# A change to a kernel

A Trainium2 kernel in Tile for eight cores. Each change is traced through the code before it is run; then its result is given, and at the end why.

## The inputs

From the reference program:

~~~python
kernel_name = 'mk_cond_resid_d2_seqx_r4_da0455'
~~~

The reference program's inputs, by name, type and shape, before any split over the cores:

~~~text
x: bfloat16 [2, 1024, 256]
cond_1024: bfloat16 [2, 256]
L0_cond_Wx: bfloat16 [256, 1024]
L0_cond_Wh: bfloat16 [256, 1024]
L0_cond_b: bfloat16 [1024]
L1_cond_W_router: bfloat16 [8, 512]
L1_cond_router_bias: bfloat16 [8]
L1_cond_s_w1: bfloat16 [2, 512, 256]
L1_cond_s_w3: bfloat16 [2, 512, 256]
L1_cond_s_w2: bfloat16 [2, 256, 512]
L1_cond_r_w1: bfloat16 [8, 256, 256]
L1_cond_r_w2: bfloat16 [8, 256, 256]
~~~

## The kernel

This version passes the check below.

~~~python
import numpy as np
import concourse.bass as bass
from concourse import mybir
from concourse.masks import make_identity
AF = mybir.ActivationFunctionType
OP = mybir.AluOpType
F32 = mybir.dt.float32
BF = mybir.dt.bfloat16
K = 6
LOW = 5
W = 20
NBS = (84, 64, 64, 64)
STARTS = (0, 84, 148, 212)
NBLK = 4
NT = 276
NEG = -29952.0
SETTLED = 0.01
POOLED = ()
ALL = ("core_a", "core_b", "hbm")
GROUP = [list(range(8))]
def input_shard_spec():
    return {
        "L1_cond_r_w1": (ALL, None, None),
        "L1_cond_r_w2": (ALL, None, None),
        "L1_cond_s_w1": ("core_a", ("core_b", "hbm"), None),
        "L1_cond_s_w3": ("core_a", ("core_b", "hbm"), None),
        "L1_cond_s_w2": ("core_a", None, ("core_b", "hbm")),
    }
def kernel(tc, ins, outs):
    nc = tc.nc
    out = outs[0][:, :, :]
    ins = {k: v[tuple(slice(None) for _ in v.shape)] for k, v in ins.items()}
    x = ins["x"].flatten_outer_dims()
    cond = ins["cond_1024"]
    ET = mybir.EngineType
    spid = nc.sync.partition_id()
    own = nc.s_assert_within(spid * 256, 0, 1792, skip_runtime_bounds_check_because="rank is 0 to 7")
    with (
        tc.sbuf_pool(name="sb", bufs=1) as sb,
        tc.psum_pool(name="ps", bufs=1) as pp,
    ):
        def bank(i, dt=F32):
            return pp.tile([128, 512 if dt == F32 else 1024], dt, name=f"bank{i}", tag=f"p{i}")
        xs = sb.tile([128, 2, 256], BF, name="xs")
        xs2 = sb.tile([W, 256], BF, name="xs2")
        wx = sb.tile([128, 2, 1024], BF, name="wx")
        wh = sb.tile([128, 2, 1024], BF, name="wh")
        cT = sb.tile([128, 2], BF, name="cT")
        wxv = ins["L0_cond_Wx"].rearrange("(k p) m -> p k m", p=128)
        whv = ins["L0_cond_Wh"].rearrange("(k p) m -> p k m", p=128)
        dum = sb.tile([1, 1], F32, name="dum")
        nc.gpsimd.memset(dum[:], 0.0)
        c2 = sb.tile([128, 2, 2], BF, name="c2")
        c2r = sb.tile([2, 256], BF, name="c2r")
        warm = sb.tile([128, 512], BF, name="warm")
        bw = sb.tile([128, 1024], BF, name="bw")
        nc.vector.memset(bw[:], 0.0)
        nc.vector.memset(warm[:], 0.0)
        nc.vector.memset(bw[32:33, 256:512], NEG)
        nc.vector.memset(bw[64:65, 512:768], NEG)
        off = ((spid % 4 + 3) // 4) * W
        row0 = nc.s_assert_within(spid * 256 - off, 0, 1792, skip_runtime_bounds_check_because="rank is 0 to 7")
        with tc.manual_schedule(engines={ET.Activation, ET.SP}):
            nc.scalar.dma_start(out=wx[:, :, 0:640], in_=wxv[:, :, 0:640])
            nc.scalar.dma_start(out=c2r[:], in_=cond)
            nc.sync.dma_start(out=xs[:], in_=x[bass.ds(own, 256), :].rearrange("(t p) d -> p t d", p=128))
            nc.sync.dma_start(out=xs2[:], in_=x[bass.ds(row0, W), :])
            nc.scalar.dma_start(out=bw[0:1, :], in_=ins["L0_cond_b"][None, :])
            nc.scalar.dma_start(out=wx[:, :, 640:1024], in_=wxv[:, :, 640:1024])
            nc.scalar.activation(out=dum[:], in_=dum[:], func=AF.Sigmoid)
            nc.sync.dma_start(out=wh[:], in_=whv)
        vpid = nc.vector.partition_id()
        rw1 = sb.tile([128, 2, 256], BF, name="rw1")
        rw2 = sb.tile([128, 2, 256], BF, name="rw2")
        sw1 = sb.tile([128, 256], BF, name="sw1")
        sw3 = sb.tile([128, 256], BF, name="sw3")
        sw2 = sb.tile([128, 2, 128], BF, name="sw2")
        nc.sync.dma_start(out=rw1[:], in_=ins["L1_cond_r_w1"].rearrange("o (k p) d -> p (o k) d", p=128))
        nc.sync.dma_start(out=rw2[:], in_=ins["L1_cond_r_w2"].rearrange("o (k p) d -> p (o k) d", p=128))
        nc.sync.dma_start(out=sw1[:], in_=ins["L1_cond_s_w1"].flatten_outer_dims())
        nc.sync.dma_start(out=sw3[:], in_=ins["L1_cond_s_w3"].flatten_outer_dims())
        nc.sync.dma_start(out=sw2[:], in_=ins["L1_cond_s_w2"].rearrange("o (k p) h -> p (o k) h", p=128))
        wr = sb.tile([8, 512], BF, name="wr")
        nc.sync.dma_start(out=wr[:], in_=ins["L1_cond_W_router"])
        rb = sb.tile([128, 8], BF, name="rb")
        nc.sync.dma_start(out=rb[:], in_=ins["L1_cond_router_bias"].partition_broadcast(128))
        ident = sb.tile([128, 128], BF, name="ident")
        make_identity(nc, ident[:])
        ident32 = sb.tile([128, 128], F32, name="ident32")
        nc.gpsimd.tensor_copy(out=ident32[:], in_=ident[:])
        pw0 = bank(7)
        for n in (512, 512, 512, 512, 512, 384):
            nc.tensor.matmul(pw0[:, 0:n], lhsT=warm[:, 0:128], rhs=warm[:, 0:n], start=True, stop=True)
        first8 = sb.tile([128, 8], F32, name="first8")
        nc.vector.memset(first8[:], 0.0)
        nc.vector.memset(first8[:, 0:1], 1.0)
        nc.vector.memset(first8[:, 4:5], 1.0)
        rr = [sb.tile([128, 96], BF, name=f"rr{i}") for i in range(2)]
        for i in range(2):
            nc.vector.memset(rr[i][:], 0.0)
            nc.vector.memset(rr[i][0:1, :], 1.0)
        nc.vector.tensor_copy(out=rr[0][32:33, W:W + 1], in_=first8[32:33, bass.ds(vpid, 1)])
        nc.vector.tensor_copy(out=rr[0][64:65, W - 1:W], in_=first8[64:65, bass.ds(vpid, 1)])
        h0T = sb.tile([128, 2], BF, name="h0T")
        order = {ET.PE, ET.Activation, ET.DVE}
        xT = sb.tile([128, 2, NT], BF, name="xT")
        with tc.manual_schedule(engines=order):
            for t in range(2):
                pX = bank(6 + t, BF)
                for k in range(2):
                    nc.tensor.transpose(pX[:, k * 128:(k + 1) * 128], xs[:, t, k * 128:(k + 1) * 128], ident[:])
                dst, src = xT[:, :, W + t * 128:W + (t + 1) * 128], pX[:, 0:256].rearrange("p (k n) -> p k n", k=2)
                if t == 0:
                    nc.vector.tensor_copy(out=dst, in_=src)
                else:
                    for k in range(2):
                        nc.tensor.transpose(pX[:, 256 + 2 * k:258 + 2 * k], c2r[:, k * 128:(k + 1) * 128], ident[:2, :2])
                    nc.scalar.copy(out=dst, in_=src)
                    nc.vector.tensor_copy(out=c2[:].rearrange("p b k -> p k b"), in_=pX[:, 256:260].rearrange("p (k b) -> p k b", k=2))
            nc.vector.tensor_copy(out=cT[:].rearrange("p (o k) -> p o k", o=1), in_=c2[:, bass.ds(vpid // 4, 1), :])
            nc.vector.tensor_scalar(out=h0T[:], in0=cT[:], scalar1=first8[:, bass.ds(vpid, 1)], scalar2=None, op0=OP.mult)
        mine = sb.tile([128, 14 * 128], BF, name="mine")
        every = sb.tile([128, 8, 14 * 128], BF, name="every")
        wrT = sb.tile([128, 4, 8], BF, name="wrT")
        blocks = []
        for k in range(2):
            for j in range(2):
                blocks.append(rw1[:, j, k * 128:(k + 1) * 128])
        for k in range(2):
            for j in range(2):
                blocks.append(rw2[:, j, k * 128:(k + 1) * 128])
        for src in (sw1, sw3):
            for k in range(2):
                blocks.append(src[:, k * 128:(k + 1) * 128])
        for j in range(2):
            blocks.append(sw2[:, j, :])
        def gather():
            pR = bank(6, BF)
            for k in range(4):
                nc.tensor.transpose(pR[:, k * 8:(k + 1) * 8], wr[:, k * 128:(k + 1) * 128], ident[:8, :8])
            nc.vector.tensor_copy(out=wrT[:].rearrange("p a b -> p (a b)"), in_=pR[:, 0:32])
            with tc.collective(replica_groups=GROUP, shared_outs=[every[:]], sems=1) as cc:
                (recv,) = cc.sems
                inc = cc.remote_dma_broadcast_einops(every[:], mine[:], remote_sem=recv, repeat="R p f -> S p R f")
                cc.wait_inc(recv, inc, acquire=[every[:]])
        RUNS = ((0, 4), (4, 7), (7, 9), (9, 12), (12, 14))
        def prep_mm(g):
            pW = bank(7 - g % 2, BF)
            lo, hi = RUNS[g]
            for j in range(lo, hi):
                nc.tensor.transpose(pW[:, (j - lo) * 128:(j - lo + 1) * 128], blocks[j], ident[:])
            return pW
        def prep_copy(g, pW):
            lo, hi = RUNS[g]
            nc.vector.tensor_copy(out=mine[:, lo * 128:hi * 128], in_=pW[:, 0:(hi - lo) * 128])
        pb_ = [bank(i) for i in range(6)]
        place = (pb_[4], pb_[0], 0), (pb_[1], pb_[3], 0), (pb_[5], pb_[2], 0), (pb_[1], pb_[3], 4 * NBS[1])
        def chunk(b, m):
            gi, fo, p0 = place[b]
            return (fo, p0 + (m - 2) * NBS[b]) if 2 <= m < 6 else (gi, p0 + (m - 6 if m > 5 else m + 2) * NBS[b])
        def opens(b, m):
            return m in ((0, 2) if b == 1 else (2, 6)) and b < 3
        hl = [sb.tile([128, 2, NT], BF, name=f"hl{i}") for i in range(2)]
        hb = [sb.tile([128, 2, NT], F32, name=f"hb{i}") for i in range(2)]
        db = [sb.tile([128, 2, NT + 1], BF, name=f"db{i}") for i in range(2)]
        for d in db:
            nc.vector.memset(d[:, :, 0:1], 0.0)
        tl = {}
        for nm, w, lead in (("gi", 2, 0), ("gg", 2, 0), ("fo", 4, 1), ("uu", 2, 1), ("tch", 2, 0)):
            for b in range(NBLK):
                for dt in (BF, F32):
                    tl[nm, b, dt] = sb.tile([128, w, NBS[b] + lead], dt, name=f"{nm}{b}{'l' if dt == BF else 'f'}")
        cb = [sb.tile([128, 2, NBS[b] + 1], F32, name=f"cb{b}") for b in range(NBLK)]
        for dt in (BF, F32):
            for b in range(NBLK):
                nc.gpsimd.memset(tl["fo", b, dt][:, 0:2, 0:1], 0.0)
            nc.gpsimd.memset(tl["uu", 0, dt][:, :, 0:1], 0.0)
        def hist(it):
            return hl[it % 2] if it <= LOW else hb[it % 2]
        def mms(it, b, chs=(6, 7, 0, 1, 2, 3, 4, 5)):
            c0, n = STARTS[b], NBS[b]
            for m in chs:
                pt, p0 = chunk(b, m)
                o_ap = pt[:, p0:p0 + n]
                ms = slice(m * 128, (m + 1) * 128)
                if it == 1:
                    for k in range(2):
                        nc.tensor.matmul(o_ap, lhsT=wx[:, k, ms], rhs=xT[:, k, c0:c0 + n], start=(k == 0 and opens(b, m)), stop=False, skip_group_check=True)
                    nc.tensor.matmul(o_ap, lhsT=bw[:, ms], rhs=rr[min(b, 1)][:, 0:n], start=False, stop=False, skip_group_check=True)
                else:
                    d = db[(it - 1) % 2]
                    for k in range(2):
                        nc.tensor.matmul(o_ap, lhsT=wh[:, k, ms], rhs=d[:, k, c0:c0 + n], start=False, stop=(it == K and k == 1), skip_group_check=True)
        def initial_hidden():
            for m in (6, 7, 0, 1, 2, 3, 4, 5):
                pt, p0 = chunk(0, m)
                for k in range(2):
                    nc.tensor.matmul(pt[:, p0 + W:p0 + W + 1], lhsT=wh[:, k, m * 128:(m + 1) * 128], rhs=h0T[:, k:k + 1], start=False, stop=False, skip_group_check=True)
        def gates_act(it, b):
            n = NBS[b]
            dt = BF if it <= LOW else F32
            gi, gg, fo = (tl[nm, b, dt] for nm in ("gi", "gg", "fo"))
            pg, pf, p0 = place[b]
            if (it, b) == (1, 1):
                nc.scalar.activation(out=gi[:], in_=pg[:, p0 + 2 * n:p0 + 4 * n].rearrange("p (a n) -> p a n", a=2), func=AF.Sigmoid)
                nc.scalar.activation(out=gg[:], in_=pg[:, p0:p0 + 2 * n].rearrange("p (a n) -> p a n", a=2), func=AF.Tanh)
            else:
                nc.scalar.activation(out=gg[:], in_=pg[:, p0:p0 + 2 * n].rearrange("p (a n) -> p a n", a=2), func=AF.Tanh)
                nc.scalar.activation(out=gi[:], in_=pg[:, p0 + 2 * n:p0 + 4 * n].rearrange("p (a n) -> p a n", a=2), func=AF.Sigmoid)
            nc.scalar.activation(out=fo[:, :, 1:], in_=pf[:, p0:p0 + 4 * n].rearrange("p (a n) -> p a n", a=4), func=AF.Sigmoid)
        def update(it, b):
            n = NBS[b]
            dt = BF if it <= LOW else F32
            gi, gg, fo, uu = (tl[nm, b, dt] for nm in ("gi", "gg", "fo", "uu"))
            nc.vector.tensor_tensor(out=uu[:, :, 1:], in0=gi[:], in1=gg[:], op=OP.mult)
        def carry(it, b):
            uu = tl["uu", b, BF if it <= LOW else F32]
            if b > 0:
                nc.gpsimd.tensor_copy(out=uu[:, :, 0:1], in_=cb[b - 1][:, :, NBS[b - 1]:NBS[b - 1] + 1])
        def scan(it, b):
            dt = BF if it <= LOW else F32
            fo, uu = tl["fo", b, dt], tl["uu", b, dt]
            nc.vector.tensor_tensor_scan(out=cb[b][:].rearrange("p a n -> p (a n)"), data0=fo[:, 0:2, :].rearrange("p a n -> p (a n)"), data1=uu[:].rearrange("p a n -> p (a n)"), initial=0.0, op0=OP.mult, op1=OP.add)
        x2 = sb.tile([128, 2, 256], BF, name="x2")
        bk = {}
        def back_act(it, b):
            nc.scalar.activation(out=tl["tch", b, BF if it <= LOW else F32][:], in_=cb[b][:, :, 1:], func=AF.Tanh)
        def hidden(it, b):
            c0, n = STARTS[b], NBS[b]
            dt = BF if it <= LOW else F32
            fo, tch = tl["fo", b, dt], tl["tch", b, dt]
            h = hist(it)[:, :, c0:c0 + n]
            if it == 1:
                dn = db[it % 2][:, :, c0 + 1:c0 + n + 1]
                nc.vector.tensor_tensor(out=dn, in0=fo[:, 2:4, 1:], in1=tch[:], op=OP.mult)
            else:
                nc.vector.tensor_tensor(out=h, in0=fo[:, 2:4, 1:], in1=tch[:], op=OP.mult)
        def delta(it, b):
            c0, n = STARTS[b], NBS[b]
            h = hist(it)[:, :, c0:c0 + n]
            if it == 1:
                return
            if it < K:
                was = hist(it - 1)[:, :, c0:c0 + n] if it > 2 else db[1][:, :, c0 + 1:c0 + n + 1]
                nc.vector.tensor_tensor(out=db[it % 2][:, :, c0 + 1:c0 + n + 1], in0=h, in1=was, op=OP.subtract)
            else:
                lo = max(c0, W)
                src = (xT[:, :, lo:c0 + n], hist(it)[:, :, lo:c0 + n])
                (nc.vector if b else nc.gpsimd).tensor_tensor(out=x2[:, :, lo - W:c0 + n - W], in0=src[0], in1=src[1], op=OP.add)
        slots = [(it, b) for it in range(1, K + 1) for b in range(NBLK)]
        iota = sb.tile([128, 8], F32, name="iota")
        for e in range(8):
            nc.gpsimd.memset(iota[:, e:e + 1], float(e))
        s = sb.tile([128, 2, 8], F32, name="s")
        th = sb.tile([128, 2, 8], F32, name="th")
        gates = sb.tile([128, 2, 8], F32, name="gates")
        hall = sb.tile([128, 2, 8, 128], BF, name="hall")
        fin = [sb.tile([128, 274 - 18 * t], mybir.dt.uint16, name=f"fin{t}") for t in range(2)]
        allf = [sb.tile([128, 8, 274 - 18 * t], mybir.dt.uint16, name=f"allf{t}") for t in range(2)]
        nb = [0]
        def rot():
            b_ = (0, 4, 7, 5, 2, 1, 3, 6)[nb[0] % 8]
            nb[0] += 1
            return bank(b_)
        def first_layer(dst, t, srcs, cols=(0, 128)):
            a, z = cols
            for q, pair in enumerate(srcs):
                for k in range(2):
                    nc.tensor.matmul(dst[:, q * 128 + a:q * 128 + z], lhsT=pair[k], rhs=x2[:, k, t * 128 + a:t * 128 + z], start=(q == 0 and k == 0 and a == 0), stop=(k == 1), skip_group_check=True)
        def shared_mm(t, g, into=None, cols=(0, 128), between=None):
            pa, pb = into or (rot(), rot())
            first_layer(pa, t, [[every[:, r, (8 + k) * 128:(9 + k) * 128] for k in range(2)] for r in range(4 * g, 4 * g + 4)], cols)
            if between:
                between()
            first_layer(pb, t, [[every[:, r, (10 + k) * 128:(11 + k) * 128] for k in range(2)] for r in range(4 * g, 4 * g + 4)], cols)
            return pa, pb
        sls = {}
        def shared_silu(t, g, banks):
            sl = sls[t, g] = sb.tile([128, 512], BF, name=f"sl{t}{g}")
            nc.scalar.activation(out=sl[:], in_=banks[0][:], func=AF.Silu)
        def shared_gate(t, g, banks):
            nc.vector.scalar_tensor_tensor(out=hall[:, t, 4 * g:4 * g + 4, :].rearrange("p a n -> p (a n)"), in0=banks[1][:], scalar=0.125, in1=sls[t, g][:], op0=OP.mult, op1=OP.mult)
        hhi = sb.tile([128, 2, 256], BF, name="hhi")
        hlo = sb.tile([128, 2, 256], BF, name="hlo")
        def router_known(ct, xcols):
            for t in range(2):
                o_ap = bk["r"][:, t * 8:(t + 1) * 8]
                for k in range(2):
                    nc.tensor.matmul(o_ap, lhsT=ct[:, k:k + 1].to_broadcast([128, 128]), rhs=wrT[:, 2 + k, :], start=(t == 0 and k == 0), stop=False, skip_group_check=True)
                for k in range(2):
                    nc.tensor.matmul(o_ap, lhsT=xcols[:, k, t * 128:(t + 1) * 128], rhs=wrT[:, k, :], start=False, stop=False, skip_group_check=True)
        def split(t):
            ts = slice(W + t * 128, W + (t + 1) * 128)
            d = slice(t * 128, (t + 1) * 128)
            nc.gpsimd.tensor_copy(out=hhi[:, :, d], in_=hist(K)[:, :, ts])
            nc.gpsimd.tensor_tensor(out=hlo[:, :, d], in0=hist(K)[:, :, ts], in1=hhi[:, :, d], op=OP.subtract)
        def router(t):
            o_ap = bk["r"][:, t * 8:(t + 1) * 8]
            for i, src in enumerate((hhi, hlo)):
                for k in range(2):
                    nc.tensor.matmul(o_ap, lhsT=src[:, k, t * 128:(t + 1) * 128], rhs=wrT[:, k, :], start=False, stop=(i == 1 and k == 1), skip_group_check=True)
        rb5 = sb.tile([128, 8], F32, name="rb5")
        nc.gpsimd.tensor_scalar(out=rb5[:], in0=rb[:], scalar1=0.5, scalar2=None, op0=OP.add)
        sel, mx, smk, mk, mh = (sb.tile([128, 2, 8], F32, name=nm) for nm in ("sel", "mx", "smk", "mk", "mh"))
        ix = sb.tile([128, 2, 8], mybir.dt.uint32, name="ix")
        ixf = sb.tile([128, 2, 2], F32, name="ixf")
        den, r, ok, half = (sb.tile([128, 2], F32, name=nm) for nm in ("den", "r", "ok", "half"))
        def gate_act():
            nc.scalar.activation(out=th[:].rearrange("p a b -> p (a b)"), in_=bk["r"][:, 0:16], func=AF.Tanh, scale=0.5)
        def gate1():
            v, g = nc.vector, nc.gpsimd
            v.scalar_tensor_tensor(out=sel[:], in0=th[:], scalar=0.5, in1=rb5[:].rearrange("p (o e) -> p o e", o=1).to_broadcast([128, 2, 8]), op0=OP.mult, op1=OP.add)
            g.tensor_scalar(out=s[:], in0=th[:], scalar1=0.5, scalar2=0.5, op0=OP.mult, op1=OP.add)
            for t in range(2):
                v.max(out=mx[:, t, :], in_=sel[:, t, :])
            for t in range(2):
                v.max_index(out=ix[:, t, :], in_max=mx[:, t, :], in_values=sel[:, t, :])
            v.tensor_copy(out=ixf[:], in_=ix[:, :, 0:2])
            for t in range(2):
                v.tensor_scalar(out=mk[:, t, :], in0=iota[:], scalar1=ixf[:, t, 0:1], scalar2=None, op0=OP.is_equal)
            for t in range(2):
                v.scalar_tensor_tensor(out=mk[:, t, :], in0=iota[:], scalar=ixf[:, t, 1:2], in1=mk[:, t, :], op0=OP.is_equal, op1=OP.add)
            v.tensor_tensor(out=smk[:], in0=s[:], in1=mk[:], op=OP.mult)
            v.tensor_reduce(out=den[:], in_=smk[:], axis=mybir.AxisListType.X, op=OP.add)
            v.tensor_scalar(out=r[:], in0=den[:], scalar1=1e-9, scalar2=None, op0=OP.add)
            g.tensor_scalar(out=ok[:], in0=den[:], scalar1=1e-9, scalar2=0.25, op0=OP.is_gt, op1=OP.mult)
            g.tensor_scalar(out=half[:], in0=ok[:], scalar1=-0.5, scalar2=0.125, op0=OP.mult, op1=OP.add)
            g.tensor_tensor(out=mh[:], in0=mk[:], in1=half[:].rearrange("p (t o) -> p t o", o=1).to_broadcast([128, 2, 8]), op=OP.mult)
            v.reciprocal(out=r[:], in_=r[:])
        def gate2():
            v = nc.vector
            v.tensor_tensor(out=r[:], in0=r[:], in1=ok[:], op=OP.mult)
            for t in range(2):
                v.scalar_tensor_tensor(out=gates[:, t, :], in0=smk[:, t, :], scalar=r[:, t:t + 1], in1=mh[:, t, :], op0=OP.mult, op1=OP.add)
        ges = {}
        def routed_mm(t, g):
            ph = rot()
            first_layer(ph, t, [[every[:, e, k * 256 + j * 128:k * 256 + (j + 1) * 128] for k in range(2)] for e in (2 * g, 2 * g + 1) for j in range(2)])
            return ph
        def routed_act(t, g, ph):
            ge = sb.tile([128, 2, 2, 128], BF, name=f"ge{t}{g}")
            nc.scalar.activation(out=ge[:].rearrange("p e j n -> p (e j n)"), in_=ph[:], func=AF.Gelu)
            ges[t, g] = ge
        def routed(t, g):
            routed_act(t, g, routed_mm(t, g))
        def base(t):
            o_ap = rot()[:, 0:256]
            for k in range(2):
                nc.tensor.matmul(o_ap[:, k * 128:(k + 1) * 128], lhsT=x2[:, k, t * 128:(t + 1) * 128], rhs=ident[:], start=(k == 0), stop=False, skip_group_check=True)
            for r in range(8):
                nc.tensor.matmul(o_ap, lhsT=hall[:, t, r, :], rhs=every[:, r, 12 * 128:14 * 128], start=False, stop=(r == 7), skip_group_check=True)
            nc.vector.tensor_tensor(out=fin[t][:, 0:256].bitcast(BF), in0=o_ap, in1=acc[t, "sum"][:], op=OP.add)
        acc = {}
        def weigh(t, e, y):
            ge = gates[:, t, e:e + 1]
            a = acc[t, e] = sb.tile([128, 256], F32, name=f"acc{t}{e}")
            if e < 2:
                nc.scalar.activation(out=a[:], in_=y, func=AF.Copy, scale=ge)
            else:
                eng = nc.gpsimd if (t, e) == POOLED else nc.vector
                eng.scalar_tensor_tensor(out=a[:], in0=y, scalar=ge, in1=acc[t, e - 2][:], op0=OP.mult, op1=OP.add)
        def second_one(t, e, py2, lo):
            for j in range(2):
                nc.tensor.matmul(py2[:, lo:lo + 256], lhsT=ges[t, e // 2][:, e % 2, j, :], rhs=every[:, e, 512 + j * 256:512 + (j + 1) * 256], start=(lo == 0 and j == 0), stop=(j == 1), skip_group_check=True)
        def total(t):
            a = acc[t, "sum"] = sb.tile([128, 256], F32, name=f"sum{t}")
            nc.vector.tensor_tensor(out=a[:], in0=acc[t, 6][:], in1=acc[t, 7][:], op=OP.add)
        def second(t, g):
            py2 = rot()
            for i in range(2):
                second_one(t, 2 * g + i, py2, i * 256)
            for i in range(2):
                weigh(t, 2 * g + i, py2[:, i * 256:(i + 1) * 256])
            if g == 3:
                total(t)
        def single(t, e):
            py = rot()
            second_one(t, e, py, 0)
            weigh(t, e, py[:, 0:256])
        outv = out.flatten_outer_dims().rearrange("(r t p) d -> t p r d", t=2, p=128)
        def finish(t):
            halves = [allf[t][q * 64:(q + 1) * 64] for q in range(2)]
            with tc.collective(replica_groups=GROUP, shared_outs=halves, sems=2) as cc:
                incs = [cc.remote_dma_broadcast_einops(halves[q], fin[t][q * 64:(q + 1) * 64], remote_sem=cc.sems[q], repeat="R p f -> S p R f") for q in range(2)]
                for q in range(2):
                    cc.wait_inc(cc.sems[q], incs[q], acquire=[halves[q]])
            if t == 0:
                store_half(0)
        def store_half(t):
            for q, eng in enumerate((nc.sync, nc.scalar if t else nc.sync)):
                eng.dma_start(out=outv[t][q * 64:(q + 1) * 64], in_=allf[t][q * 64:(q + 1) * 64, :, 0:256].bitcast(BF))
        def moe(banks, first, mid, end0, last, end1):
            if banks is None:
                banks = [shared_mm(0, 0), shared_mm(0, 1)]
            def routers():
                router(0)
                router(1)
            shared_silu(0, 0, banks[0])
            shared_silu(0, 1, banks[1])
            shared_gate(0, 0, banks[0])
            banks.append(shared_mm(1, 0, between=routers))
            gate_act()
            shared_gate(0, 1, banks[1])
            gate1()
            shared_silu(1, 0, banks[2])
            shared_gate(1, 0, banks[2])
            gate2()
            ph = routed_mm(0, 0)
            banks.append(shared_mm(1, 1))
            shared_silu(1, 1, banks[3])
            shared_gate(1, 1, banks[3])
            first()
            routed_act(0, 0, ph)
            mid()
            routed(0, 1)
            routed(0, 2)
            ph3 = routed_mm(0, 3)
            ph = routed_mm(1, 0)
            second(0, 0)
            routed_act(0, 3, ph3)
            second(0, 1)
            routed_act(1, 0, ph)
            routed(1, 1)
            second(0, 2)
            second(0, 3)
            second(1, 0)
            routed(1, 2)
            base(0)
            end0()
            single(1, 2)
            routed(1, 3)
            single(1, 3)
            single(1, 4)
            single(1, 5)
            second(1, 3)
            last()
            base(1)
            end1()
        halo = sb.tile([128, 2, 257], F32, name="halo")
        carried = fin[0][:, 256:274].bitcast(F32)
        def change():
            g = nc.gpsimd
            g.tensor_copy(out=carried[:, 1:3], in_=hist(K)[:, :, W - 1])
            g.tensor_copy(out=carried[:, 3:5], in_=cb[0][:, :, W])
            g.tensor_copy(out=carried[:, 5:7], in_=hist(K)[:, :, NT - 1])
            g.tensor_copy(out=carried[:, 7:9], in_=cb[3][:, :, NBS[3]])
        def last_step():
            nc.vector.tensor_tensor(out=halo[:], in0=hist(K)[:, :, W - 1:NT], in1=hist(K - 1)[:, :, W - 1:NT], op=OP.subtract)
        def largest_step():
            nc.vector.tensor_reduce(out=carried[:, 0:1], in_=halo[:], axis=mybir.AxisListType.XY, op=OP.max, apply_absolute_value=True)
        worst = sb.tile([128, 1], F32, name="worst")
        gaps = sb.tile([128, 32], F32, name="gaps")
        def compare():
            got = allf[0][:, :, 256:274].bitcast(F32)
            four = got.rearrange("p (b r) c -> p b r c", b=2)
            nc.gpsimd.tensor_tensor(out=gaps[:, 0:24].rearrange("p (b r c) -> p b r c", b=2, r=3), in0=four[:, :, 1:4, 1:5], in1=four[:, :, 0:3, 5:9], op=OP.subtract)
            nc.gpsimd.tensor_copy(out=gaps[:, 24:32], in_=got[:, :, 0])
            nc.vector.tensor_reduce(out=worst[:], in_=gaps[:], axis=mybir.AxisListType.X, op=OP.max, apply_absolute_value=True)
        def unsettled():
            pt = bank(4)
            nc.tensor.transpose(pt[0:1, 0:128], worst[:], ident32[:])
            top = sb.tile([1, 1], F32, name="top")
            nc.vector.tensor_reduce(out=top[:], in_=pt[0:1, 0:128], axis=mybir.AxisListType.X, op=OP.max)
            return top
        def sequential():
            wh32 = sb.tile([128, 2, 1024], F32, name="wh32")
            nc.vector.tensor_copy(out=wh32[:], in_=wh[:])
            xa = sb.tile([128, 2, 2048], BF, name="xa")
            hs = sb.tile([128, 2, 2048], F32, name="hs")
            for j in range(16):
                xf = sb.tile([128, 256], BF, name=f"xf{j % 2}")
                nc.sync.dma_start(out=xf[:], in_=x[j * 128:(j + 1) * 128, :])
                pX = bank(6, BF)
                for k in range(2):
                    nc.tensor.transpose(pX[:, k * 128:(k + 1) * 128], xf[:, k * 128:(k + 1) * 128], ident[:])
                nc.vector.tensor_copy(out=xa[:, :, j * 128:(j + 1) * 128], in_=pX[:, 0:256].rearrange("p (k n) -> p k n", k=2))
            h = sb.tile([128, 2, 2], F32, name="h_now")
            c = sb.tile([128, 2, 2], F32, name="c_now")
            nc.vector.tensor_copy(out=h[:].rearrange("p k b -> p b k"), in_=c2[:])
            nc.vector.memset(c[:], 0.0)
            xb = sb.tile([128, 2, 2, 8], BF, name="xb")
            h8 = sb.tile([128, 2, 2, 8], F32, name="h8")
            sg = sb.tile([128, 6, 2], F32, name="sg")
            tg = sb.tile([128, 2, 2], F32, name="tg")
            ug = sb.tile([128, 2, 2], F32, name="ug")
            xav = xa[:].rearrange("p k (b t) -> p k b t", b=2)
            hsv = hs[:].rearrange("p k (b t) -> p k b t", b=2)
            with tc.For_i(0, 128, 1) as iv:
                for b in range(2):
                    nc.vector.tensor_copy(out=xb[:, :, b, :], in_=xav[:, :, b, bass.ds(iv * 8, 8)])
                pa = bank(0)
                for m in range(8):
                    ms = slice(m * 128, (m + 1) * 128)
                    o_ap = pa[:, m * 16:(m + 1) * 16]
                    for k in range(2):
                        nc.tensor.matmul(o_ap, lhsT=wx[:, k, ms], rhs=xb[:, k].rearrange("p b t -> p (b t)"), start=(m == 0 and k == 0), stop=False, skip_group_check=True)
                    nc.tensor.matmul(o_ap, lhsT=bw[0:1, ms], rhs=rr[1][0:1, 0:16], start=False, stop=False, skip_group_check=True)
                pav = pa[:, 0:128].rearrange("p (m b t) -> p m b t", m=8, b=2)
                for t in range(8):
                    for m in range(8):
                        for k in range(2):
                            nc.tensor.matmul(pav[:, m, :, t], lhsT=wh32[:, k, m * 128:(m + 1) * 128], rhs=h[:, k, :], start=False, stop=(k == 1), skip_group_check=True)
                    nc.scalar.activation(out=sg[:], in_=pav[:, 0:6, :, t], func=AF.Sigmoid)
                    nc.scalar.activation(out=tg[:], in_=pav[:, 6:8, :, t], func=AF.Tanh)
                    nc.vector.tensor_tensor(out=ug[:], in0=sg[:, 0:2, :], in1=tg[:], op=OP.mult)
                    nc.vector.tensor_tensor(out=c[:], in0=c[:], in1=sg[:, 2:4, :], op=OP.mult)
                    nc.vector.tensor_tensor(out=c[:], in0=c[:], in1=ug[:], op=OP.add)
                    nc.scalar.activation(out=tg[:], in_=c[:], func=AF.Tanh)
                    nc.vector.tensor_tensor(out=h[:], in0=sg[:, 4:6, :], in1=tg[:], op=OP.mult)
                    nc.vector.tensor_copy(out=h8[:, :, :, t], in_=h[:])
                for b in range(2):
                    nc.vector.tensor_copy(out=hsv[:, :, b, bass.ds(iv * 8, 8)], in_=h8[:, :, b, :])
            rows = out.flatten_outer_dims()
            ct = sb.tile([128, 2], BF, name="ct")
            xc = sb.tile([128, 2, 256], BF, name="xc")
            hc = sb.tile([128, 2, 256], F32, name="hc")
            with tc.For_i(0, 8, 1) as jv:
                nc.vector.tensor_copy(out=xc[:], in_=xa[:, :, bass.ds(jv * 256, 256)])
                nc.vector.tensor_copy(out=hc[:], in_=hs[:, :, bass.ds(jv * 256, 256)])
                nc.vector.tensor_copy(out=ct[:].rearrange("p (o k) -> p o k", o=1), in_=c2[:, bass.ds(jv // 4, 1), :])
                nc.vector.tensor_tensor(out=x2[:], in0=xc[:], in1=hc[:], op=OP.add)
                nc.vector.tensor_copy(out=hhi[:], in_=hc[:])
                nc.vector.tensor_tensor(out=hlo[:], in0=hc[:], in1=hhi[:], op=OP.subtract)
                bk["r"] = bank(6)
                nb[0] = 0
                router_known(ct, xc)
                def store(t):
                    if t == 0:
                        nc.sync.dma_start(out=rows[bass.ds(jv * 256, 128), :], in_=fin[t][:, 0:256].bitcast(BF))
                    else:
                        nc.vector.tensor_copy(out=allf[t][:, bass.ds(jv, 1), :], in_=fin[t][:].rearrange("p (o d) -> p o d", o=1))
                moe(None, lambda: None, lambda: None, lambda: store(0), lambda: None, lambda: store(1))
        pd = bank(7)
        bk["r"] = bank(6)
        with tc.manual_schedule(engines=order):
            for i, (it, b) in enumerate(slots):
                back = slots[i - 2] if i > 1 else None
                if i == 0:
                    mms(1, 1, (0, 1, 2, 3, 4))
                    pH = bank(6, BF)
                    for k in range(2):
                        nc.tensor.transpose(pH[:, k * W:(k + 1) * W], xs2[:, k * 128:(k + 1) * 128], ident[:W, :W])
                    nc.vector.tensor_copy(out=xT[:, :, 0:W], in_=pH[:, 0:2 * W].rearrange("p (k n) -> p k n", k=2))
                    mms(1, 1, (6, 7, 5))
                    gates_act(1, 1)
                    mms(1, 0)
                    initial_hidden()
                    gates_act(1, 0)
                    update(1, 1)
                    mms(1, 2)
                    pW = prep_mm(0)
                    gates_act(1, 2)
                elif i > 2:
                    mms(it, b)
                    gates_act(it, b)
                if 2 <= i < 6:
                    pW = prep_mm(i - 1)
                if i:
                    back_act(*slots[i - 1])
                if back:
                    hidden(*back)
                if i != 1:
                    update(it, b)
                carry(it, b)
                if back:
                    delta(*back)
                if 2 <= i < 6:
                    prep_copy(i - 1, pW)
                scan(it, b)
                if i == 0:
                    prep_copy(0, pW)
                if i == 6:
                    gather()
                if i == 11:
                    router_known(cT, xT[:, :, W:NT])
                if i == len(slots) - 1:
                    split(0)
            for _ in range(2):
                nc.tensor.matmul(pd[:], lhsT=warm[:, 0:128], rhs=warm[:], start=True, stop=True)
            edge = STARTS[1] - W
            early = [(rot(), rot()) for _ in range(2)]
            shared_mm(0, 0, early[0], (0, edge))
            back_act(*slots[-1])
            for sl_ in slots[-2:]:
                hidden(*sl_)
                delta(*sl_)
            split(1)
            shared_mm(0, 0, early[0], (edge, 128))
            shared_mm(0, 1, early[1])
            last_step()
            moe(early, largest_step, change, lambda: finish(0), compare, lambda: finish(1))
            top = unsettled()
        bad = nc.values_load(top[:].bitcast(mybir.dt.int32), min_val=0, max_val=2**31 - 1, skip_runtime_bounds_check_because="any bit pattern of a maximum of absolute values")
        with tc.If(bad > int(np.float32(SETTLED).view(np.int32))):
            sequential()
        store_half(1)
~~~

## The check

Each version is built for the chip and then run in the instruction-level simulator with its race detector on. The run must end, and the outputs must be finite and agree with the reference within bounds. A version can fail by a data race, a semaphore race, a deadlock, NaN or inf, wrong values, a read of memory that it has not written, or a refusal by the build. The simulator fills memory that was never written with NaN and refuses most reads of bytes that still belong to an earlier tile. Tile gives a tile its slot at its first write; tiles of one tag take their slots in the order in which the code first writes them, while other ready work may be reordered; a deadlock over slots is found when the kernel is built.

## Change 1, to the kernel above

~~~diff
--- before.py
+++ after.py
@@ -15,7 +15,7 @@
 NT = 276
 NEG = -29952.0
 SETTLED = 0.01
-POOLED = ()
+POOLED = (1, 5)
 ALL = ("core_a", "core_b", "hbm")
 GROUP = [list(range(8))]
 def input_shard_spec():
~~~

### Trace

1. The diff has one hunk. `POOLED = ()` becomes `POOLED = (1, 5)`. The name is read in one place, `eng = nc.gpsimd if (t, e) == POOLED else nc.vector` inside `weigh`. No tag, shape, semaphore or index is altered. What can move is the engine of one `scalar_tensor_tensor`, whose operands are `a` (tile `acc15`), `y`, `ge` and `acc[1, 3]`.

2. Does the comparison ever hold? Before, `(t, e) == ()` is false for every pair, so all of these ran on the Vector engine. After, it holds for t = 1, e = 5 only. In `moe`, the second half runs `second(1, 0)` with e = 0 and 1, then `single(1, 2)`, `single(1, 3)`, `single(1, 4)`, `single(1, 5)`, then `second(1, 3)` with e = 6 and 7. So `single(1, 5)` reaches `weigh(1, 5, py[:, 0:256])`, and 5 is not below 2, so the else branch is taken. The line is live once in the main path and once more in the trace of `sequential()`, which also calls `moe`.

3. First trips of the loop by hand: `weigh(0, 0, ...)` and `weigh(0, 1, ...)` use `nc.scalar.activation`, untouched. A middle trip, `weigh(0, 5, ...)` from `second(0, 2)`, compares (0, 5) with (1, 5) and stays on `nc.vector`. The last, `weigh(1, 7, ...)`, also stays on `nc.vector`. Exactly one call changes engine.

4. Which memory does each operand of that call lie in? `a = acc[t, e] = sb.tile([128, 256], F32, name=f"acc{t}{e}")` is SBUF. `ge = gates[:, t, e:e + 1]` is a [128, 1] slice of `gates`, SBUF. `acc[t, e - 2][:]` is `acc13`, SBUF, written earlier by `weigh(1, 3, ...)` on the Vector engine. The remaining one is `in0=y`.

5. Where does `y` come from? In `single`: `py = rot()`, then `second_one(t, e, py, 0)`, then `weigh(t, e, py[:, 0:256])`. `rot` returns `bank(b_)`, and `bank` is `pp.tile([128, 512 ...], dt, name=f"bank{i}", tag=f"p{i}")`, with `pp` opened by `tc.psum_pool(name="ps", bufs=1)`. So `y` is columns 0 to 255 of a PSUM bank holding fp32, written by the two matmuls of `second_one`. No copy to SBUF stands between the matmuls and `weigh`.

6. Can the Pool engine read it? The Trainium skill's page on PSUM states that GpSimd can neither read nor write PSUM, and that an operation there with a PSUM operand fails the compiler back end's verifier. `scalar_tensor_tensor` with `in0=y` is such an operation. The engine is named explicitly by `nc.gpsimd`, not by `nc.any`, so there is no rerouting to an engine that can reach PSUM.

7. Does the rest of the kernel keep Pool off PSUM? `split` reads `hist(K)`, an SBUF tile; `carry` reads `cb`, SBUF; `gate1` uses `g` on `th`, `den`, `ok` and `mk`, all SBUF, while the tanh out of `bk["r"]` is on the Scalar engine. `delta` adds `xT` and `hist` in SBUF. So the changed call is the only Pool instruction with a PSUM operand.

8. Would ordering be an issue if the build accepted it? The consumer `acc[1, 7]` uses `acc[1, 5]`, and `total(1)` follows; these are tile accesses, and Tile derives the semaphores from tile accesses. The `manual_schedule(engines=order)` list holds PE, Activation and DVE, not Pool, and the cross-engine waits still come from Tile. Nothing there races on the printed lines. Bank reuse by `rot` likewise waits on the release that follows the reader.

9. Could the values or space fail earlier than that? The tile `acc15` has the same shape and dtype, so space is unchanged, and the arithmetic formula is unchanged. No deadlock arises from slots, since the order of first writes in code and the accesses of each tile are the same, and Pool is not in the `manual_schedule` list. These questions close.

10. Weighing: one certain fault, a Pool read of `py[:, 0:256]` in PSUM, present on every schedule and met when the kernel is built, before any simulated run. The forecast is that the build refuses the version after change 1 for an operand that the engine cannot access.

Verdict before the run: the build refuses it (chance of passing: 2 in 100).

### Result

The version was refused by the build.

~~~text
ValueError: I-1300: Engine Pool is invalid for TensorScalarPtr instruction. Must be DVE. A scalar_tensor_tensor runs only on the Vector engine (DVE), and the compiler refuses the program. Use nc.vector.scalar_tensor_tensor
~~~

## Trying a fix

The message rejects the opcode: a `scalar_tensor_tensor` (TensorScalarPtr) on engine Pool "Must be DVE", so even with every operand in SBUF it would be refused. Steps 2 and 3 find the one call concerned, `weigh(1, 5, ...)`, which `POOLED = (1, 5)` moves to `nc.gpsimd`; `moe` traces it also for `sequential()`. The trace missed this rule. Its own fault in step 6 is real as well: `in0=y` is a slice of a PSUM bank. A repair has to supply an operation that Pool has, on SBUF operands alone. The Scalar engine can write `y` times `ge` into `acc15`, as it does for `e < 2`, and Pool can then add `acc[1, 3]` by `tensor_tensor`. Restoring Vector would undo the change. The other `scalar_tensor_tensor` calls, in `shared_gate`, `gate1` and `gate2`, are on Vector.

~~~diff
--- before.py
+++ after.py
@@ -355,9 +355,10 @@
             ge = gates[:, t, e:e + 1]
             a = acc[t, e] = sb.tile([128, 256], F32, name=f"acc{t}{e}")
-            if e < 2:
+            if e < 2 or (t, e) == POOLED:
                 nc.scalar.activation(out=a[:], in_=y, func=AF.Copy, scale=ge)
-            else:
-                eng = nc.gpsimd if (t, e) == POOLED else nc.vector
-                eng.scalar_tensor_tensor(out=a[:], in0=y, scalar=ge, in1=acc[t, e - 2][:], op0=OP.mult, op1=OP.add)
+            if (t, e) == POOLED:
+                nc.gpsimd.tensor_tensor(out=a[:], in0=a[:], in1=acc[t, e - 2][:], op=OP.add)
+            elif e >= 2:
+                nc.vector.scalar_tensor_tensor(out=a[:], in0=y, scalar=ge, in1=acc[t, e - 2][:], op0=OP.mult, op1=OP.add)
         def second_one(t, e, py2, lo):
             for j in range(2):
~~~

Pool now receives only a `tensor_tensor` add on fp32 SBUF tiles, a form that `compare` already uses there, and PSUM is read by the Scalar engine. The in-place add reuses `acc15`, so no space is added, and Tile orders the write, the add and the read by `weigh(1, 7, ...)`. One more Activation instruction enters the fixed order, after the matmuls it needs. Its dependencies form no cycle. The product and sum keep the formula, so a second fault is unlikely. Chance of passing: 92 in 100.

The patched version passed the check.

The pass confirms that the build accepts the patched `weigh` and that its values agree; the patched version was not run on a chip. The patch cures the fault for the check. It gives up part of the change: Scalar does the scaling, so Pool keeps only the addition. The forecast's "a form that `compare` already uses there" holds for `tensor_tensor` on fp32, but `compare` subtracts. Its "the one call concerned" is one call in `moe`, which is traced twice, so two calls are concerned.

## Why change 1 failed

The build's message gives the deciding rule: the instruction exists on the Vector engine alone, wherever its operands lie. The PSUM rule of step 6 applies as well, but whether the builder would have reported it alone was not tested. Before the change `POOLED = ()`, which no pair equals, kept the `scalar_tensor_tensor` of `weigh` on the Vector engine.

On a chip. The build refuses this version, so no program exists and nothing reaches a chip.

The trace in hindsight. The forecast was right, but by a wrong cause: the trace found the right call and engine, yet blamed its PSUM operand. Steps 2 and 4 to 6 led to it. The PSUM violation is real by the skill page, but is not the fault reported; the patched version does not have it.

Step 3 is false in "Exactly one call changes engine": one call site does, but `moe` is traced twice, in the main path and in `sequential()`, so two calls do, as step 2 itself says. Step 7 repeats the miscount in "the changed call is the only Pool instruction with a PSUM operand". Step 10 is false in "one certain fault, a Pool read of `py[:, 0:256]` in PSUM": there are two, and the reported one is the instruction's engine, so its forecast of a refusal "for an operand that the engine cannot access" names the wrong reason. The refusal left step 8's ordering untested; the patched run bears on it only for Pool's `tensor_tensor`.

To carry over. When a change moves an instruction to another engine, check first that the engine has that instruction at all, as `scalar_tensor_tensor` is Vector-only, and then that it can reach each operand's memory, as Pool cannot reach PSUM.
